# A change to a kernel

A Trainium2 kernel in raw Bass. Each change is traced through the code before it is run; then its result is given, and at the end why.

## The inputs

From the reference program:

~~~python
kernel_name = 'mk_seq_preln_d1_jaxref_r8_71cda4'
~~~

The reference program's inputs, by name, type and shape:

~~~text
L0_attn_x: float32 [16, 256, 128]
L0_attn_w_q: float32 [16, 128]
L0_attn_b_q: float32 [16]
L0_attn_w_k: float32 [16, 128]
L0_attn_b_k: float32 [16]
L0_ffn_Wqkv: float32 [6, 128, 3072]
L0_ffn_q_scale: float32 [6, 64]
L0_ffn_k_scale: float32 [6, 64]
L0_ffn_Wo: float32 [6, 1024, 128]
L0_ffn_ln_g: float32 [6, 128]
L0_ffn_ln_b: float32 [6, 128]
L0_ffn_W1: float32 [6, 128, 682]
L0_ffn_b1: float32 [6, 682]
L0_ffn_W2: float32 [6, 341, 128]
L0_ffn_b2: float32 [6, 128]
~~~

## The kernel

This version passes the check below. Parts that the changes do not touch are left out, as marked.

~~~python
from contextlib import ExitStack
import numpy as np
import concourse.bass as bass
from concourse import mybir
F32 = mybir.dt.float32
F32R = mybir.dt.float32r
BF16 = mybir.dt.bfloat16
I32 = mybir.dt.int32
ALU = mybir.AluOpType
ACT = mybir.ActivationFunctionType
AX = mybir.AxisListType
B, S, D = 16, 256, 128
E = 16
DEPTH, HEADS, DH, WIN = 6, 16, 64, 32
INNER = HEADS * DH
NW = S // WIN
HALF = DH // 2
HPG = 4
G = HEADS // HPG
FF = int(D * 4 * 2 / 3)
FCH = [min(128, FF - c * 128) for c in range((FF + 127) // 128)]
NT = B * S // 128
TPB = S // 128
RING = 2 * G
CLOCKS = DEPTH * B * G
PAIRS = B // 2
LAG_R, LAG_S, LAG_T, LAG_PV = 5, 6, 7, 8
LAG_F = 4
FU = 8
NEWTON = 14
MAGIC = float(0x5F3759DF)
LN_EPS = 1e-5
MASKED = -1e30
ORDER = [0, 2, 1, 3, 4, 6, 5, 7]
NEG = -10000.0
def constants():
# ... lines 37 to 60 left out
    c["rot"] = np.stack([np.tile(x.T, (HPG, 1)) for x in tabs], 1).astype(np.float32)
# ... lines 62 to 65 left out
CONST_NAMES = ["ident", "sel", "mean", "wmask", "rot", "cmask"]
def live(m):
    return not isinstance(m, int) or 0 <= m < CLOCKS
def wait(eng, sem, value):
    if isinstance(value, int) and value <= 0:
        return
    eng.wait_ge(sem, value)
def wait_apart(eng, sem, value, settled):
    if isinstance(value, int) and value <= 0:
        return
    if not isinstance(value, int):
        value = eng.to_reg(value)
    eng.wait_ge(settled, 1)
    eng.wait_ge(sem, value)
# ... lines 80 to 95 left out
def build(nc, a, out):
    with ExitStack() as ctx:
        def sb(name, shape, dt=F32):
            return ctx.enter_context(nc.sbuf_tensor(name, shape, dt))
        def sem(name):
            return ctx.enter_context(nc.semaphore(name))
        ps = [ctx.enter_context(nc.psum_tensor(f"bank{i}", [128, 512], F32)) for i in range(8)]
        p_qk, p_v, p_t, p_s, p_o, p_rb = ps[0:2], ps[2], ps[3], ps[4], ps[5:7], ps[7]
        x1_dram = nc.dram_tensor("x1_scratch", [128, NT, D], F32, kind="Internal").ap()
        X = sb("X", [128, B, S + 1])
# ... lines 106 to 123 left out
        probs = sb("probs", [128, 2, NW, 2 * WIN])
        pt = sb("pt", [128, 2, 4, 128])
        vring = sb("vring", [128, RING, 4, 256])
        ot = sb("ot", [128, RING, 2, S])
        f_xs = sb("f_xs", [128, S])
# ... lines 129 to 134 left out
        ident = sb("ident", [128, 128])
# ... lines 136 to 142 left out
        r_rows = sb("r_rows", [96, S], BF16)
        r_sel = sb("r_sel", [96, 2 * G, 128], BF16)
# ... lines 145 to 152 left out
        def flat(t, pattern):
            return t[:].rearrange(pattern)
# ... lines 155 to 183 left out
        W = type("Sems", (), q)
        rb = p_rb[:]
        rb2 = rb.rearrange("p (s t) -> p s t", s=2)
# ... lines 187 to 189 left out
        def _(sp):
            for c in range(4):
                sp.dma_start(x_tok[:, 8 * c:8 * c + 8, :],
                             a["L0_attn_x"].rearrange("b (t p) d -> p (b t) d", p=128)[:, 8 * c:8 * c + 8, :]
                             ).then_inc(W.x_load, 16)
            sp.dma_start(ident[:], a["ident"]).then_inc(W.cload, 16)
            sp.dma_start(sel[:], a["sel"]).then_inc(W.cload, 16)
            sp.dma_start(mean[:], a["mean"]).then_inc(W.cload, 16)
# ... lines 198 to 205 left out
            def load_rest(layer):
                sp.dma_start(w1_raw, a["L0_ffn_W1"][layer]).then_inc(W.rest_load, 16)
                sp.dma_start(w2[:, 0:2, :], a["L0_ffn_W2"][layer, 0:256, :].rearrange("(c p) d -> p c d", p=128)
                             ).then_inc(W.rest_load, 16)
                sp.dma_start(w2[0:FCH[2], 2, :], a["L0_ffn_W2"][layer, 256:FF, :]).then_inc(W.rest_load, 16)
            def load_wo(layer):
                sp.dma_start(wo[:], a["L0_ffn_Wo"][layer].rearrange("(c p) d -> p c d", p=128)
                             ).then_inc(W.wo_load, 16)
# ... lines 214 to 222 left out
            def clocks(n0, lo_c, hi_c):
                for c in range(lo_c, hi_c):
                    m = n0 + c - LAG_R
                    if not live(m):
                        continue
                    wait_apart(sp, W.r_used, m * 2 + 1, W.zeroed)
                    wait_apart(sp, W.s_done, m - 1, W.zeroed)
                    wait_apart(sp, W.spread, m * 64, W.zeroed)
                    for j in range(HPG):
                        rows = slice(HALF * j, HALF * (j + 1))
                        sp.dma_start(qbd[rows, c % 2, :, :, j, :],
                                     qr[rows, :, :].rearrange("p x (w t) -> p x w t", w=NW)).then_inc(W.spread, 16)
            clocks(0, 0, RING)
            clocks(RING, 0, RING)
            with sp.Fori(0, DEPTH - 1) as layer:
# ... lines 238 to 240 left out
                for j in range(2):
# ... lines 242 to 245 left out
                    clocks(n0, 0, 6)
                    wait_apart(sp, W.f_done, (il + (B - 1)) * FU + 1, W.zeroed)
                    load_wo(layer + 1)
                    clocks(n0, 6, RING)
                wait_apart(sp, W.f_free, (il + B) * FU + 1, W.zeroed)
                load_rest(layer + 1)
                wait_apart(sp, W.lo_ready, (layer + 2) * G, W.zeroed)
# ... lines 253 to 256 left out
            clocks(CLOCKS, 0, RING)
            sp.wait_ge(W.pv_done, 2 * CLOCKS)
            sp.wait_ge(W.x1_saved, 16)
            sp.dma_start(x1_back, x1_dram).then_inc(W.x1_loaded, 16)
# ... lines 261 to 268 left out
        def _(pe):
            mm = nc.tensor.matmul
            def split3(dst, w_hi, w_lo, x_hi, x_lo):
                mm(dst, w_lo, x_hi, start=True, stop=False)
                mm(dst, w_hi, x_lo, start=False, stop=False)
                return mm(dst, w_hi, x_hi, start=False, stop=True)
            pe.wait_ge(W.cload, 16 * CLOADS)
            with pe.Fori(0, B) as b:
# ... lines 277 to 296 left out
                for t in range(TPB):
                    for k in range(TPB):
                        ins = mm(ps[4][:, 128 * t:128 * t + 128], pt_a[:, k, 128 * t:128 * t + 128], xl[:, k, :],
                                 start=(k == 0), stop=(k == TPB - 1))
                ins.then_inc(W.a_av, 1)
            with pe.Fori(0, B) as b:
                pe.wait_ge(W.a_xl, b + (B + 1))
                for t in range(TPB):
                    ins = nc.tensor.transpose(ps[0][:, 128 * t:128 * t + 128], xl[:, t, :], ident[:])
                ins.then_inc(W.y_tr, 1)
                pe.wait_ge(W.y_out, b + 1)
# ... lines 308 to 311 left out
            def body(n0, i0, s1, s3):
                for c in range(RING):
                    n, g, h = n0 + c, c % G, c // G
                    i = i0 + h
                    proj = live(n) and s1 is not None
                    fb = i - LAG_F
                    units = fb * FU + 2 * g
                    def attend(e):
                        m = n - LAG_PV
                        if not live(m):
                            return
                        if e == 0:
                            wait(pe, W.t_out, m + 1)
                            wait(pe, W.v_out, m * 2 + 2)
                        wait(pe, W.o_out, m * 4 - 2 + 2 * e)
                        rows = slice(64 * e, 64 * e + 64)
                        for hp in range(2):
                            for t in range(4):
                                col = (hp * 4 + t) * 64
                                ins = mm(p_o[e][:, col:col + 64], vring[rows, c, t, 128 * hp:128 * hp + 128],
                                         pt[rows, c % 2, t, 64 * hp:64 * hp + 64], start=True, stop=True)
                        ins.then_inc(W.pv_done, 1)
                    def project(s):
                        wait(pe, W.rot_done, n * 4 - 2 + 2 * s)
                        xh, xl_ = xs_hi[:, h, WIN:], xs_lo[:, h, WIN:]
                        for half in range(2):
                            ins = split3(p_qk[s][:, S * half:S * half + S], qk_hi[:, g, s, half, :],
                                         qk_lo[:, g, s, half, :], xh, xl_)
                        ins.then_inc(W.qk_done, 1)
                    def values(k):
                        wait(pe, W.v_out, n * 2 + k)
                        for t in (2 * k, 2 * k + 1):
                            toks = slice(128 * (t // 2) + WIN * (t % 2), 128 * (t // 2) + WIN * (t % 2) + 128)
                            ins = split3(p_v[:, 256 * (t - 2 * k):256 * (t - 2 * k) + 256], xs_hi[:, h, toks],
                                         xs_lo[:, h, toks], v_hi[:, g, :], v_lo[:, g, :])
                        ins.then_inc(W.v_done, 1)
                    def feed(late):
                        u = 2 * g + late
                        wait(pe, W.f_free, fb * FU + u + 1)
                        if u == 0:
                            wait(pe, W.o_out, fb * (4 * G) + 4 * G)
                            if g == 0:
                                wait(pe, W.wo_load, wo_count)
                            for k in range(2 * G):
                                ins = mm(rb[:, 0:S], wo[:, k, :], ot[:, G * h + k // 2, k % 2, :],
                                         start=(k == 0), stop=(k == 2 * G - 1))
                        elif u == 1:
                            wait(pe, W.fx_ready, fb * 2 + 2)
                            ins = mm(rb[:, 0:S], mean[:], f_xs[:], start=True, stop=True)
                        elif u == 2:
                            wait(pe, W.fsq_ready, fb + 1)
                            for t in range(TPB):
                                ins = mm(rb[:, t:t + 1], f_sq[:, 128 * t:128 * t + 128], mean[:, 0:1],
                                         start=True, stop=True)
                        elif u == 3:
                            wait(pe, W.lnewton, fb * NEWTON + NEWTON)
                            for t in range(TPB):
                                for k in range(3):
                                    ins = mm(rb[:, 128 * t:128 * t + 128],
                                             rl_parts[:, k, t:t + 1].to_broadcast([128, 128]),
                                             ident_b[:], start=(k == 0), stop=(k == 2))
                        elif u < 7:
                            k = u - 4
                            wait(pe, W.fn_lo, fb + 1)
                            if k == 0:
                                wait(pe, W.w1lo_ready, w1_count)
                            for v in range(2):
                                ins = split3(rb[0:FCH[k], S * v:S * v + S], w1_hi[:, k, v, 0:FCH[k]],
                                             w1_lo[:, k, v, 0:FCH[k]], f_hi[:], f_lo[:])
                        else:
                            for k, w in enumerate(FCH):
                                ins = mm(rb[:, 0:S], w2[0:w, k, :], hid[0:w, k, :], start=(k == 0), stop=(k == 2))
                        ins.then_inc(W.f_done, 1)
                    attend(0)
                    if live(n - 1):
                        wait(pe, W.sq_done, n * 2)
                        if isinstance(units, int) and units <= 0:
                            wait(pe, W.r_used, (n - 1 - LAG_R) * 2 + 2)
                            wait(pe, W.n_copied, n - 1)
                            wait(pe, W.rt_out, (n - 2) // G)
                        else:
                            wait(pe, W.f_free, units + 1)
                        for t in range(TPB):
                            for s in range(2):
                                for half in range(2):
                                    ins = mm(rb[:, (2 * t + s) * HPG:(2 * t + s) * HPG + HPG],
                                             squares[:, s, half, 128 * t:128 * t + 128], sel[:],
                                             start=(half == 0), stop=(half == 1))
                        ins.then_inc(W.n_done, 1)
                    if proj:
                        if g == 0:
                            wait(pe, W.xs_ready, i * 2 + 2)
                        project(0)
                        values(0)
                    if g == 1 and live(n - 2):
                        wait(pe, W.newton, i * NEWTON)
                        if live(n - 1):
                            wait(pe, W.n_copied, n)
                        else:
                            wait(pe, W.f_free, units + 1)
                        for t in range(TPB):
                            ins = nc.tensor.transpose(rbb[0:96, 128 * t:128 * t + 128],
                                                      r_parts[:, t, :, :].rearrange("p k x -> p (k x)"), ident_b[:])
                        ins.then_inc(W.rt_done, 1)
                    attend(1)
                    m = n - LAG_R
                    if live(m):
                        if g == 1:
                            wait(pe, W.rt_out, i)
                        elif live(n - 1):
                            wait(pe, W.n_copied, n)
                        else:
                            wait(pe, W.f_free, units + 1)
                        for s in range(2):
                            ins = mm(rb2[:, s, :], r_sel[:, s * G + (g - LAG_R) % G, :], r_rows[:],
                                     start=True, stop=True)
                        ins.then_inc(W.r_done, 1)
                    m = n - LAG_S
                    if live(m):
                        wait(pe, W.centred, m)
                        wait(pe, W.r_used, m * 2 + 2)
                        wait(pe, W.spread, m * 64 + 64)
                        slot_k, slot_q = (c - LAG_S) % RING, (c - LAG_S + LAG_R) % 2
                        ins = mm(p_s[:], ident_b[:], wmask[:], start=True, stop=False, skip_group_check=True)
                        for w in range(NW):
                            lo = max(0, w - 1) * WIN
                            hi = (w + 1) * WIN
                            end = 2 * WIN * (ORDER.index(w) + 1)
                            dst = p_s[:, end - (hi - lo):end]
                            for half in range(2):
                                ins = mm(dst, qbd[:, slot_q, half, w, :, :].rearrange("p j t -> p (j t)"),
                                         rotated[:, slot_k, 1, half, lo:hi], start=False,
                                         stop=(w == NW - 1 and half == 1), skip_group_check=True)
                        ins.then_inc(W.s_done, 1)
                    if s3 is not None:
                        if live(n - LAG_R):
                            wait(pe, W.r_used, (n - LAG_R) * 2 + 2)
                        feed(0)
                    if proj:
                        project(1)
                    m = n - LAG_T
                    if live(m):
                        wait(pe, W.scaled, m + 1)
                        wait(pe, W.t_out, m)
                        pm = probs[:, (c - LAG_T) % 2, :, :].rearrange("p w k -> p (w k)")
                        for t in range(4):
                            ins = nc.tensor.transpose(p_t[:, 128 * t:128 * t + 128], pm[:, 128 * t:128 * t + 128],
                                                      ident[:])
                        ins.then_inc(W.t_done, 1)
                    if proj:
                        values(1)
                    if s3 is not None:
                        feed(1)
            wo_count, w1_count = 16, 1
            def reload_projection(layer):
                wait_apart(pe, W.lo_ready, (layer + 2) * G, W.zeroed)
            def reload_rest(layer):
                wait_apart(pe, W.wo_load, (layer + 2) * 16, W.zeroed)
                wait_apart(pe, W.rest_load, (layer + 2) * 48, W.zeroed)
                wait_apart(pe, W.w1lo_ready, layer + 2, W.zeroed)
            pe.wait_ge(W.wo_load, 16)
            pe.wait_ge(W.rest_load, 48)
            schedule(pe, body, reload_projection, reload_rest)
            with pe.Fori(0, B) as b:
                pe.wait_ge(W.fin_copy, b + 1)
                wait(pe, W.fin_add, b + 1)
                for t in range(TPB):
                    ins = nc.tensor.transpose(ps[0][:, 128 * t:128 * t + 128], x_fin[:, 128 * t:128 * t + 128],
                                              ident[:])
                ins.then_inc(W.fin_tr, 1)
        @block.vector
        def _(dve):
            v = nc.vector
            def inverse_root(s, y, t, parts, done, base):
                step = [0]
                def link(ins):
                    step[0] += 1
                    ins.then_inc(done, 1)
                    dve.wait_ge(done, base + step[0])
                link(v.tensor_scalar(y.bitcast(I32), s.bitcast(I32), -0.5, MAGIC, ALU.mult, ALU.add))
                for _ in range(3):
                    link(v.tensor_tensor(t, y, y, ALU.mult))
                    link(v.scalar_tensor_tensor(t, t, -0.5, s, ALU.mult, ALU.mult))
                    link(v.scalar_tensor_tensor(y, t, 1.5, y, ALU.add, ALU.mult))
                if parts is not None:
                    link(v.tensor_copy(parts[0], y))
                    link(v.tensor_tensor(t, y, parts[0], ALU.subtract))
                    link(v.tensor_copy(parts[1], t))
                    link(v.tensor_tensor(parts[2], t, parts[1], ALU.subtract))
            dve.wait_ge(W.cload, 16 * CLOADS)
            v.tensor_copy(r_sel[:], r_sel_f).then_inc(W.mask_ready, 1)
            v.tensor_copy(ident_b[:], ident[:]).then_inc(W.consts, 1)
            v.tensor_copy(wmask[:], wmask_f).then_inc(W.mask_ready, 1)
            def layer_norm(k):
# ... lines 506 to 518 left out
            def normed(b):
                return v.tensor_tensor(xl, xc_tok.rearrange("p (b t) d -> p b t d", t=TPB)[:, b, :, :],
                                       st[:, 2, :].rearrange("p (b t) -> p b t", t=TPB)[:, b, :]
                                       .unsqueeze(2).to_broadcast([128, TPB, D]), ALU.mult)
# ... lines 523 to 526 left out
            with dve.Fori(0, B) as b:
# ... lines 528 to 534 left out
                dve.wait_ge(W.a_masked, 2 * b + 2)
                v.tensor_reduce(amx, sc, AX.X, ALU.max, negate=True).then_inc(W.a_max, 1)
                dve.wait_ge(W.a_exp, 2 * b + 2)
                v.reciprocal(arec, asum).then_inc(W.a_rec, 1)
# ... lines 539 to 549 left out
            def split_projection(count):
                for g in range(G):
                    dve.wait_ge(W.hi_ready, count * (3 * G) + 3 * g + 3)
                    for s in range(2):
                        src = raw[:, INNER * s + 256 * g:INNER * s + 256 * g + 256].rearrange(
                            "p (h x f) -> p x h f", h=HPG, x=2)
                        hi = qk_hi[:, g, s, :, :].bitcast(F32).rearrange("p x (h f) -> p x h f", h=HPG)
                        lo = qk_lo[:, g, s, :, :].rearrange("p x (h f) -> p x h f", h=HPG)
                        v.tensor_tensor(lo, src, hi, ALU.subtract)
                    v.tensor_tensor(v_lo[:, g, :], raw[:, 2 * INNER + 256 * g:2 * INNER + 256 * g + 256],
                                    v_hi[:, g, :].bitcast(F32), ALU.subtract).then_inc(W.lo_ready, 1)
            def tables(layer, count):
                v.tensor_copy(qks[:], qks_all[:, layer, :]).then_inc(W.tab_ready, 1)
                dve.wait_ge(W.tab_ready, count * 9 + 1)
                for s in range(2):
                    for half in range(2):
                        v.tensor_scalar(tab[:, s, 0, half, :], rot[:, 2 * s, :], qks[:, 2 * s + half:2 * s + half + 1],
                                        None, ALU.mult).then_inc(W.tab_ready, 1)
                        v.tensor_scalar(tab[:, s, 1, half, :], rot[:, 2 * s + 1, :],
                                        qks[:, 2 * s + 1 - half:2 * s + 2 - half], -1.0 if half == 0 else 1.0,
                                        ALU.mult, ALU.mult).then_inc(W.tab_ready, 1)
                wait_apart(dve, W.tab_ready, count * 9 + 9, W.zeroed)
            def split_w1(count):
                dve.wait_ge(W.w1hi_ready, count * 6 + 6)
                for k, w in enumerate(FCH):
                    for g in range(2):
                        off = (FF if g == 0 else 0) + 128 * k
                        ins = v.tensor_tensor(w1_lo[:, k, g, 0:w], w1_raw[:, off:off + w],
                                              w1_hi[:, k, g, 0:w].bitcast(F32), ALU.subtract)
                ins.then_inc(W.w1lo_ready, 1)
            def vectors(layer, count):
                v.tensor_copy(vecs[:], vecs_all[:, layer, :]).then_inc(W.vec_ready, 1)
                wait_apart(dve, W.vec_ready, count + 1, W.zeroed)
            def shift_rest(batch, h, count):
                wait(dve, W.fc_ready, count * 2 + 2)
                for lo in (0, 64):
                    rows = slice(lo, lo + 64)
                    off = 1 - lo // 64
                    v.tensor_tensor(xs_lo[rows, h, WIN:], X[rows, batch, off:off + S],
                                    xs_hi[rows, h, WIN:].bitcast(F32), ALU.subtract).then_inc(W.xs_ready, 1)
            split_projection(0)
            tables(0, 0)
# ... lines 592 to 597 left out
            def body(n0, i0, s1, s3):
                for c in range(RING):
                    n, g, h = n0 + c, c % G, c // G
                    i = i0 + h
                    proj = live(n) and s1 is not None
                    fb = i - LAG_F
                    def turn(s):
                        wait(dve, W.sq_done, n * 2 + 1 + s)
                        wait(dve, W.added, n * 2 + s)
                        if s == 1:
                            wait(dve, W.s_done, n - RING + 1)
                        src = p_qk[s][:].rearrange("p (x t) -> p x t", x=2)
                        v.tensor_tensor(rotated[:, c, s, :, :], src, tab[:, s, 0, :, :], ALU.mult
                                        ).then_inc(W.rot_done, 1)
                        v.tensor_tensor(turned[:], src[:, ::-1, :], tab[:, s, 1, :, :], ALU.mult
                                        ).then_inc(W.rot_done, 1)
                    def feed(late):
                        u = 2 * g + late
                        pair = s3 * 2 + h
                        wait(dve, W.f_done, fb * FU + u + 1)
                        xb = X[:, pair, 1:S + 1]
                        if u == 0:
                            v.tensor_tensor(xb, rb[:, 0:S], xb, ALU.add).then_inc(W.f_free, 1)
                        elif u == 1:
                            v.tensor_tensor(f_xc[:], f_xs[:], rb[:, 0:S], ALU.subtract).then_inc(W.f_free, 1)
                        elif u == 2:
                            v.tensor_scalar(lv[:, 0, :], rb[:, 0:TPB], LN_EPS, None, ALU.add).then_inc(W.f_free, 1)
                            dve.wait_ge(W.f_free, fb * FU + 3 + 1)
                            inverse_root(lv[:, 0, :], lv[:, 1, :], lv[:, 2, :],
                                         [rl_parts[:, k, :] for k in range(3)], W.lnewton, fb * NEWTON)
                        elif u == 3:
                            v.tensor_tensor(f_xc[:], f_xc[:], rb[:, 0:S], ALU.mult).then_inc(W.f_free, 1)
                            dve.wait_ge(W.f_free, fb * FU + 4 + 1)
                            v.tensor_scalar(f_xc[:], f_xc[:], vecs[:, 0:1], vecs[:, 1:2], ALU.mult, ALU.add
                                            ).then_inc(W.fn_ready, 1)
                        elif u < 7:
                            k = u - 4
                            w = FCH[k]
                            dve.wait_ge(W.gelu_done, fb * 3 + k + 1)
                            v.scalar_tensor_tensor(hid[0:w, k, :], rb[0:w, S:2 * S], vecs[0:w, 6 + k:7 + k],
                                                   f_sq[0:w, :], ALU.add, ALU.mult).then_inc(W.f_free, 1)
                        else:
                            v.scalar_tensor_tensor(xb, rb[:, 0:S], vecs[:, 2:3], xb, ALU.add, ALU.add
                                                   ).then_inc(W.f_free, 1)
                    if live(n - 1):
                        k = HPG * ((g - 1) % G)
                        wait(dve, W.n_done, n)
                        v.tensor_scalar(norm[:, :, :, k:k + HPG],
                                        rb[:, 0:4 * HPG].rearrange("p (t s j) -> p t s j", t=TPB, s=2), 1e-24, None,
                                        ALU.max).then_inc(W.n_copied, 1)
                        if g == 0:
                            wait(dve, W.n_copied, n)
                            wait(dve, W.rt_done, i - 1)
                            two = lambda t: t[:].rearrange("p t s x -> p t (s x)")
                            inverse_root(two(norm), two(nt_y), two(nt_t), [r_parts[:, :, k, :] for k in range(3)],
                                         W.newton, (i - 1) * NEWTON)
                    if proj:
                        turn(0)
                    if g == 1 and live(n - 2):
                        wait(dve, W.rt_done, i)
                        wait(dve, W.r_done, n - LAG_R)
                        v.tensor_copy(r_rows[:], rbb[0:96, 0:S]).then_inc(W.rt_out, 1)
                    m = n - LAG_R
                    if live(m):
                        slot = (c - LAG_R) % RING
                        wait(dve, W.r_done, m + 1)
                        wait(dve, W.added, m * 2 + 2)
                        wait(dve, W.spread, m * 64)
                        for s in range(2):
                            src = rotated[:, slot, s, :, :]
                            v.tensor_tensor(qr[:] if s == 0 else src, src,
                                            rb2[:, s, :].unsqueeze(1).to_broadcast([128, 2, S]), ALU.mult
                                            ).then_inc(W.r_used, 1)
                    m = n - LAG_S
                    if live(m):
                        wait(dve, W.s_done, m + 1)
                        sc3 = p_s[:].rearrange("p (w k) -> p w k", w=NW)
                        v.tensor_reduce(top[:], sc3, AX.X, ALU.max).then_inc(W.top_done, 1)
                        wait(dve, W.top_done, m + 1)
                        wait(dve, W.t_done, m - 1)
                        v.tensor_tensor(probs[:, (c - LAG_S) % 2, :, :], sc3,
                                        top[:].unsqueeze(2).to_broadcast([128, NW, 2 * WIN]), ALU.subtract
                                        ).then_inc(W.centred, 1)
                    if s3 is not None:
                        feed(0)
                    if proj:
                        turn(1)
                    if s3 is not None:
                        feed(1)
                    if live(m):
                        slot = (c - LAG_S) % 2
                        wait(dve, W.exp_done, m + 1)
                        v.tensor_reduce(total[:, 0, :], probs[:, slot, :, :], AX.X, ALU.add).then_inc(W.summed, 1)
                        wait(dve, W.summed, m + 1)
                        wait(dve, W.scaled, m)
                        v.reciprocal(total[:, 1, :], total[:, 0, :]).then_inc(W.total_done, 1)
                    if proj and g == 2:
                        shift_rest(s1 * 2 + 1 if h == 0 else (s1 * 2 + 2) % B, 1 - h, i + 1)
            def reload_projection(layer):
                split_projection(layer + 1)
                tables(layer + 1, layer + 1)
            def reload_rest(layer):
                split_w1(layer + 1)
                vectors(layer + 1, layer + 1)
            schedule(dve, body, reload_projection, reload_rest)
            dve.wait_ge(W.x1_loaded, 16)
            xb1 = x1_back.rearrange("p (b t) d -> p b t d", t=TPB)
            with dve.Fori(0, B) as b:
                dve.wait_ge(W.fin_tr, b + 1 + 1)
                v.tensor_tensor(xb1[:, b, :, :], xb1[:, b, :, :],
                                ps[0][:, 0:S].rearrange("p (t d) -> p t d", t=TPB), ALU.add).then_inc(W.fin_add, 1)
        @block.scalar
        def _(act):
            A = nc.scalar.activation
            def copy(dst, src):
                return A(dst, src, ACT.Copy)
            def layer_norm(k):
                act.wait_ge(W.a_dve, k + 1)
                A(sq_tok, xc_tok, ACT.Square).then_inc(W.a_step, 1)
            layer_norm(0)
            act.wait_ge(W.cload, 16 * CLOADS)
            with act.Fori(0, B) as b:
                act.wait_ge(W.a_tr, b + 1)
                copy(xl_t, ps[0][:, 0:S]).then_inc(W.a_trc, 1)
                act.wait_ge(W.a_qk, b + 1)
                for s in range(2):
# ... lines 724 to 729 left out
                act.wait_ge(W.a_ptr, b + 1)
                copy(pt_a, ps[3][:].rearrange("p (k q) -> p k q", k=TPB)).then_inc(W.a_ptc, 1)
            layer_norm(1)
            act.wait_ge(W.zeroed, 1)
            with act.Fori(0, B) as b:
                act.wait_ge(W.y_tr, b + 1 + 1)
                copy(X[:, b, 1:S + 1], ps[0][:, 0:S]).then_inc(W.y_out, 1)
            def split_projection(count, done):
                act.wait_ge(W.wload, (count + 1) * 16)
                if done is not None:
                    act.wait_ge(W.v_done, done)
                for g in range(G):
                    for s in range(2):
                        src = raw[:, INNER * s + 256 * g:INNER * s + 256 * g + 256].rearrange(
                            "p (h x f) -> p x h f", h=HPG, x=2)
                        copy(qk_hi[:, g, s, :, :].rearrange("p x (h f) -> p x h f", h=HPG), src
                             ).then_inc(W.hi_ready, 1)
                    copy(v_hi[:, g, :], raw[:, 2 * INNER + 256 * g:2 * INNER + 256 * g + 256]).then_inc(W.hi_ready, 1)
            def shift_split(batch, h):
                for lo in (0, 64):
                    rows = slice(lo, lo + 64)
                    off = 1 - lo // 64
                    copy(xs_hi[rows, h, WIN:], X[rows, batch, off:off + S]).then_inc(W.fc_ready, 1)
            def split_w1(count):
                act.wait_ge(W.rest_load, (count + 1) * 48)
                for k, w in enumerate(FCH):
                    for g in range(2):
                        off = (FF if g == 0 else 0) + 128 * k
                        copy(w1_hi[:, k, g, 0:w], w1_raw[:, off:off + w]).then_inc(W.w1hi_ready, 1)
            split_projection(0, None)
            split_w1(0)
# ... lines 761 to 763 left out
            def body(n0, i0, s1, s3):
                for c in range(RING):
                    n, g, h = n0 + c, c % G, c // G
                    i = i0 + h
                    proj = live(n) and s1 is not None
                    fb = i - LAG_F
                    def square(s):
                        wait(act, W.qk_done, n * 2 + 1 + s)
                        wait(act, W.n_done, n)
                        A(squares[:, s, :, :], p_qk[s][:].rearrange("p (x t) -> p x t", x=2), ACT.Square
                          ).then_inc(W.sq_done, 1)
                    def values(k):
                        wait(act, W.v_done, n * 2 + 1 + k)
                        wait(act, W.pv_done, (n - RING) * 2 + 2)
                        copy(vring[:, c, 2 * k:2 * k + 2, :], p_v[:].rearrange("p (t d) -> p t d", t=2)
                             ).then_inc(W.v_out, 1)
                    def feed(late):
                        u = 2 * g + late
                        if u == 1:
                            wait(act, W.f_free, fb * FU + 2 + 1)
                            A(f_sq[:], f_xc[:], ACT.Square).then_inc(W.fsq_ready, 1)
                        elif 4 <= u < 7:
                            k = u - 4
                            w = FCH[k]
                            wait(act, W.f_done, fb * FU + u + 1)
                            A(f_sq[0:w, :], rb[0:w, 0:S], ACT.Gelu, bias=vecs[0:w, 3 + k:4 + k]
                              ).then_inc(W.gelu_done, 1)
                    if proj:
                        square(0)
                        values(0)
                    m = n - LAG_PV
                    if live(m):
                        wait(act, W.f_done, (i - 4) * FU + 1)
                        for e in range(2):
                            wait(act, W.pv_done, m * 2 + 1 + e)
                            for k in range(2):
                                rows = slice(64 * k, 64 * k + 64)
                                src = p_o[e][rows, :].rearrange("p (a t x) -> p a t x", t=2, x=2 * WIN)[
                                    :, :, :, WIN * k:WIN * k + WIN]
                                dst = ot[rows, c, :, :].rearrange("p a t -> p (a t)").rearrange(
                                    "p (a e t x) -> p a e t x", e=2, t=2, x=WIN)[:, :, e, :, :]
                                copy(dst, src).then_inc(W.o_out, 1)
                    if s3 is not None:
                        feed(0)
                    if proj:
                        square(1)
                    m = n - LAG_S
                    if live(m):
                        slot = (c - LAG_S) % 2
                        wait(act, W.centred, m + 1)
                        A(probs[:, slot, :, :], probs[:, slot, :, :], ACT.Exp).then_inc(W.exp_done, 1)
                    m = n - LAG_T
                    if live(m):
                        wait(act, W.t_done, m + 1)
                        wait(act, W.pv_done, m * 2 - 2)
                        copy(pt[:, (c - LAG_T) % 2, :, :], p_t[:].rearrange("p (t x) -> p t x", t=4)
                             ).then_inc(W.t_out, 1)
                    if proj:
                        values(1)
                        if g == 1:
                            wait(act, W.f_free, (i - 4) * FU + 1)
                            wait(act, W.v_done, i * (2 * G))
                            shift_split(s1 * 2 + 1 if h == 0 else (s1 * 2 + 2) % B, 1 - h)
                    if s3 is not None and g == 0:
                        wait(act, W.f_free, fb * FU + 1 + 1)
                        for lo in (0, 64):
                            rows = slice(lo, lo + 64)
                            off = 1 - lo // 64
                            copy(f_xs[rows, :], X[rows, s3 * 2 + h, off:off + S]).then_inc(W.fx_ready, 1)
                    if s3 is not None:
                        feed(1)
            def reload_projection(layer):
                split_projection(layer + 1, (layer + 1) * (2 * B * G))
            def reload_rest(layer):
                split_w1(layer + 1)
                act.wait_ge(W.vec_ready, layer + 2)
            schedule(act, body, reload_projection, reload_rest)
            act.wait_ge(W.f_free, DEPTH * B * FU + 1)
            with act.Fori(0, B) as b:
                wait(act, W.fin_tr, b + 1)
                copy(x_fin, X[:, b, 1:S + 1]).then_inc(W.fin_copy, 1)
        @block.gpsimd
        def _(pool):
            gp = nc.gpsimd
            for first in (W.f_free, W.a_av, W.y_tr, W.fin_add, W.fin_tr):
                pool.sem_inc(first, 1)
            gp.memset(X[:, :, 0:1], 0.0).then_inc(W.pool_zero, 1)
            gp.memset(xs_hi[:, :, 0:WIN].bitcast(F32), 0.0).then_inc(W.pool_zero, 1)
            gp.memset(xs_lo[:, :, 0:WIN].bitcast(F32), 0.0).then_inc(W.pool_zero, 1)
            gp.memset(qbd[:], 0.0).then_inc(W.pool_zero, 1)
            pool.wait_ge(W.pool_zero, 4)
            gp.memset(top[:], 0.0).then_inc(W.zeroed, 1)
            gp.memset(nt_t[:], 0.0).then_inc(W.consts, 1)
            gp.memset(nt_y[:], 0.0).then_inc(W.consts, 1)
            pool.wait_ge(W.consts, 3)
            def body(n0, i0, s1, s3):
                for c in range(RING):
                    n, g, h = n0 + c, c % G, c // G
                    i = i0 + h
                    proj = live(n) and s1 is not None
                    fb = i - LAG_F
                    def add(s):
                        wait(pool, W.rot_done, n * 4 + 2 + 2 * s)
                        x = rotated[:, c, s, :, :]
                        gp.tensor_tensor(x, x, turned[:], ALU.add).then_inc(W.added, 1)
                    if proj:
                        add(0)
                    if proj:
                        add(1)
                    m = n - LAG_S
                    if live(m):
                        wait(pool, W.total_done, m + 1)
                        x = probs[:, (c - LAG_S) % 2, :, :]
                        gp.tensor_tensor(x, x, total[:, 1, :].unsqueeze(2).to_broadcast([128, NW, 2 * WIN]),
                                         ALU.mult).then_inc(W.scaled, 1)
                    if s3 is not None and g == 1:
                        wait_apart(pool, W.fn_ready, fb + 1, W.zeroed)
                        gp.tensor_copy(f_hi[:], f_xc[:]).then_inc(W.fn_hi, 1)
                        wait(pool, W.fn_hi, fb + 1)
                        gp.tensor_tensor(f_lo[:], f_xc[:], f_hi[:].bitcast(F32), ALU.subtract).then_inc(W.fn_lo, 1)
            schedule(pool, body, lambda layer: None, lambda layer: None)
CLOADS = 11
_INS = ['L0_attn_x', 'L0_ffn_Wqkv', 'L0_ffn_Wo', 'L0_ffn_W1', 'L0_ffn_W2']
def lay_out(x):
# ... lines 888 to 890 left out
    got["qks"] = np.tile(np.concatenate(qks, 2), (HPG, 1, 1))
# ... lines 892 to 894 left out
    b1 = np.asarray(x["L0_ffn_b1"])
    for k, off in ((3, FF), (6, 0)):
        for c, m in enumerate(FCH):
            vecs[0:m, :, k + c] = b1[:, off + 128 * c:off + 128 * c + m].T
    got["vecs"] = vecs
    return {n: np.ascontiguousarray(v) for n, v in got.items()}
def kernel(**inputs):
# ... lines 902 to 905 left out
    nc = _bacc.Bacc("TRN2", target_bir_lowering=False, num_devices=1)
    values = {name: _np.ascontiguousarray(inputs[name]) for name in _INS}
    values.update(lay_out(inputs))
    values.update(constants())
    arrays, handles = {}, {}
    for name, value in values.items():
        arrays[f"in_{name}"] = value
        handles[name] = nc.dram_tensor(f"in_{name}", value.shape, _mybir.dt.from_np(value.dtype),
                                       kind="ExternalInput").ap()
    out = nc.dram_tensor("out_0", (B, S, D), F32, kind="ExternalOutput").ap()
# ... lines 916 to 919 left out
~~~

## The check

Each version is built for the chip and then run in the instruction-level simulator with its race detector on. The run must end, and the outputs must be finite and agree with the reference within bounds. A version can fail by a data race, a semaphore race, a deadlock, NaN or inf, wrong values, a read of memory that it has not written, or a refusal by the build. The simulator fills memory that was never written with NaN and refuses most reads of bytes that still belong to an earlier tile.

## Change 1, to the kernel above

~~~diff
--- before.py
+++ after.py
@@ -391,6 +391,8 @@
                             wait(pe, W.rt_out, (n - 2) // G)
                         else:
                             wait(pe, W.f_free, units + 1)
+                            if c == 0:
+                                wait(pe, W.r_used, (n - 1 - LAG_R) * 2 + 2)
                         for t in range(TPB):
                             for s in range(2):
                                 for half in range(2):
@@ -414,18 +416,21 @@
                                                       r_parts[:, t, :, :].rearrange("p k x -> p (k x)"), ident_b[:])
                         ins.then_inc(W.rt_done, 1)
                     attend(1)
-                    m = n - LAG_R
+                    m = n - LAG_T
                     if live(m):
-                        if g == 1:
+                        wait(pe, W.scaled, m + 1)
+                        wait(pe, W.t_out, m)
+                        pm = probs[:, (c - LAG_T) % 2, :, :].rearrange("p w k -> p (w k)")
+                        for t in range(4):
+                            ins = nc.tensor.transpose(p_t[:, 128 * t:128 * t + 128], pm[:, 128 * t:128 * t + 128],
+                                                      ident[:])
+                        ins.then_inc(W.t_done, 1)
+                    if s3 is not None:
+                        if g == 1 and live(n - 2):
                             wait(pe, W.rt_out, i)
                         elif live(n - 1):
                             wait(pe, W.n_copied, n)
-                        else:
-                            wait(pe, W.f_free, units + 1)
-                        for s in range(2):
-                            ins = mm(rb2[:, s, :], r_sel[:, s * G + (g - LAG_R) % G, :], r_rows[:],
-                                     start=True, stop=True)
-                        ins.then_inc(W.r_done, 1)
+                        feed(0)
                     m = n - LAG_S
                     if live(m):
                         wait(pe, W.centred, m)
@@ -443,24 +448,25 @@
                                          rotated[:, slot_k, 1, half, lo:hi], start=False,
                                          stop=(w == NW - 1 and half == 1), skip_group_check=True)
                         ins.then_inc(W.s_done, 1)
+                    m = n - LAG_R
+                    if live(m):
+                        if s3 is not None:
+                            wait(pe, W.f_free, units + 1 + 1)
+                        else:
+                            wait(pe, W.n_copied, n)
+                        if g == 1:
+                            wait(pe, W.rt_out, i)
+                        for s in range(2):
+                            ins = mm(rb2[:, s, :], r_sel[:, s * G + (g - LAG_R) % G, :], r_rows[:],
+                                     start=True, stop=True)
+                        ins.then_inc(W.r_done, 1)
+                    if proj:
+                        project(1)
+                    if proj:
+                        values(1)
                     if s3 is not None:
                         if live(n - LAG_R):
                             wait(pe, W.r_used, (n - LAG_R) * 2 + 2)
-                        feed(0)
-                    if proj:
-                        project(1)
-                    m = n - LAG_T
-                    if live(m):
-                        wait(pe, W.scaled, m + 1)
-                        wait(pe, W.t_out, m)
-                        pm = probs[:, (c - LAG_T) % 2, :, :].rearrange("p w k -> p (w k)")
-                        for t in range(4):
-                            ins = nc.tensor.transpose(p_t[:, 128 * t:128 * t + 128], pm[:, 128 * t:128 * t + 128],
-                                                      ident[:])
-                        ins.then_inc(W.t_done, 1)
-                    if proj:
-                        values(1)
-                    if s3 is not None:
                         feed(1)
             wo_count, w1_count = 16, 1
             def reload_projection(layer):
@@ -657,6 +663,8 @@
                         wait(dve, W.rt_done, i)
                         wait(dve, W.r_done, n - LAG_R)
                         v.tensor_copy(r_rows[:], rbb[0:96, 0:S]).then_inc(W.rt_out, 1)
+                    if s3 is not None:
+                        feed(0)
                     m = n - LAG_R
                     if live(m):
                         slot = (c - LAG_R) % RING
@@ -679,11 +687,9 @@
                                         top[:].unsqueeze(2).to_broadcast([128, NW, 2 * WIN]), ALU.subtract
                                         ).then_inc(W.centred, 1)
                     if s3 is not None:
-                        feed(0)
+                        feed(1)
                     if proj:
                         turn(1)
-                    if s3 is not None:
-                        feed(1)
                     if live(m):
                         slot = (c - LAG_S) % 2
                         wait(dve, W.exp_done, m + 1)
@@ -803,8 +809,20 @@
                                 dst = ot[rows, c, :, :].rearrange("p a t -> p (a t)").rearrange(
                                     "p (a e t x) -> p a e t x", e=2, t=2, x=WIN)[:, :, e, :, :]
                                 copy(dst, src).then_inc(W.o_out, 1)
+                    m = n - LAG_T
+                    if live(m):
+                        wait(act, W.t_done, m + 1)
+                        wait(act, W.pv_done, m * 2 - 2)
+                        copy(pt[:, (c - LAG_T) % 2, :, :], p_t[:].rearrange("p (t x) -> p t x", t=4)
+                             ).then_inc(W.t_out, 1)
                     if s3 is not None:
                         feed(0)
+                    if s3 is not None and g == 0:
+                        wait(act, W.f_free, fb * FU + 1 + 1)
+                        for lo in (0, 64):
+                            rows = slice(lo, lo + 64)
+                            off = 1 - lo // 64
+                            copy(f_xs[rows, :], X[rows, s3 * 2 + h, off:off + S]).then_inc(W.fx_ready, 1)
                     if proj:
                         square(1)
                     m = n - LAG_S
@@ -812,24 +830,12 @@
                         slot = (c - LAG_S) % 2
                         wait(act, W.centred, m + 1)
                         A(probs[:, slot, :, :], probs[:, slot, :, :], ACT.Exp).then_inc(W.exp_done, 1)
-                    m = n - LAG_T
-                    if live(m):
-                        wait(act, W.t_done, m + 1)
-                        wait(act, W.pv_done, m * 2 - 2)
-                        copy(pt[:, (c - LAG_T) % 2, :, :], p_t[:].rearrange("p (t x) -> p t x", t=4)
-                             ).then_inc(W.t_out, 1)
                     if proj:
                         values(1)
                         if g == 1:
                             wait(act, W.f_free, (i - 4) * FU + 1)
                             wait(act, W.v_done, i * (2 * G))
                             shift_split(s1 * 2 + 1 if h == 0 else (s1 * 2 + 2) % B, 1 - h)
-                    if s3 is not None and g == 0:
-                        wait(act, W.f_free, fb * FU + 1 + 1)
-                        for lo in (0, 64):
-                            rows = slice(lo, lo + 64)
-                            off = 1 - lo // 64
-                            copy(f_xs[rows, :], X[rows, s3 * 2 + h, off:off + S]).then_inc(W.fx_ready, 1)
                     if s3 is not None:
                         feed(1)
             def reload_projection(layer):
~~~

### Trace

1. Hunks in order.
 - PE, norms: at `c == 0` the else branch adds a `W.r_used` wait; bank `rb` (ps[7]).
 - PE: the LAG_T transposes (`probs` → `p_t`) and `feed(0)` move ahead of the scores. The new gate before `feed(0)` is `rt_out` or `n_copied`.
 - PE: the R broadcast (`rb2`, `r_done`) moves behind the scores, gated by `f_free` at `units + 1 + 1`, or `n_copied`, plus `rt_out` at g == 1. Then come `project(1)`, `values(1)` and `feed(1)` after `r_used`.
 - DVE: `feed(0)` moves before the `r_used` multiplies, `feed(1)` before `turn(1)`.
 - ACT: the `pt` copy goes before `feed(0)`, the `f_xs` copy before `square(1)`.
 No shape or allocation changes.

2. Bank 7, middle trip with s3 set, g = 2. PE order is norms, `feed(0)` u=4, R, `feed(1)` u=5. Norms wait `f_free` ≥ units+1. The pool's initial increment makes that mean "all units before u=4 drained", the last clock's `feed(1)` among them. That feed waited `r_used`, so the old R is read out as well. `feed(0)` waits `n_copied` ≥ n. R waits `units + 2`, which is u=4 drained. ACT also reads `rb` for gelu, but DVE waits `gelu_done` before its own read and increment. `feed(1)` waits `r_used` at (n-5)*2+2. Each occupant is closed by its last reader.

3. g == 1 adds the 96-row transposes. They wait `n_copied` ≥ n; `feed(0)` then waits `rt_out` ≥ i, incremented by the copy of `rbb`. R waits `rt_out` again, so `r_rows` is fresh. DVE overwrites `r_rows` only after `r_done` ≥ n-5, broadcasts through clock n-6, issued one trip earlier. No cycle.

4. First trips, s3 None, n < 16. At n=5, g=1: R waits `n_copied` 5 and `rt_out` 1, both DVE work ahead of the multiply. At n=6 the norms have units = -20, so the integer branch waits `r_used` 2. At n=15 units is -2, the same branch. At the first clock with feeds, n=16, units is 0: an integer takes the first branch; a register takes the else branch, where `f_free` ≥ 1 proves nothing about the preceding R. Does that leave R of clock 15 unprotected? The added `c == 0` wait is (16-1-5)*2+2 = 22, exactly the multiplies through clock 10. Closed. At n=17 units is 2, and `feed(1)` already waited.

5. Last trips, n=384..399. n=384 has norms, since clock 383 is live. At n=385 norms are gone; transposes wait `f_free` units+1 and `feed(0)` waits `rt_out`. At 386..388 `feed(0)` relies on its own `f_free` wait, and R on units+2. After 388 R ends and `live(n - LAG_R)` drops the `r_used` wait.

6. Could the early transposes hang? At n they need `scaled` ≥ n-6, clock n-7, produced by the pool in trip n-1 after DVE's `total_done` there. DVE trip n-1 needs only PE work of n-1: `feed(1)`, then `project(1)` through ACT's `square(1)`. PE has issued those. `p_t` reuse waits `t_out` n-7, copied in ACT's trip n-1. `pt` waits `pv_done` 2m-2, two clocks back, matching its two slots. DVE overwrites `probs` after `t_done` n-7, covering clock n-8.

7. Cycle through the feeds at g = 0: ACT's attention copies wait `f_done` fb*8+1, which is `feed(0)`. Does PE need those copies first? `attend(1)` waits `o_out` 4(n-8), the previous clock's copies; transposes need trip n-1. No. ACT's `f_xs` waits `f_free` fb*8+2 from DVE's early `feed(0)`; PE `feed(1)` waits `fx_ready`, and `project(1)` is already issued for `square(1)`.

8. DVE `feed(1)` now precedes `turn(1)`. PE reaches `feed(1)` through `project(1)` (`rot_done` 4n, the previous `turn(1)`), `values(1)` (`v_out` 2n+1, ACT `values(0)`), and `r_used`, earlier on DVE. At g=1 it also needs `lnewton`: 1+9+4 = 14 links, done in `feed(0)`. Nothing waits on this trip's `turn(1)`. u=2 needs `fsq_ready` from the preceding ACT trip; u=4 needs `fn_lo` from the pool's preceding trip.

9. Scores no longer follow R of the same clock; they use clock n-6, whose `r_used` and `spread` they wait for. `qr` reuse still waits `spread` m*64. Slot n%8 in `turn(1)` waits `s_done` n-7, covering clock n-8.

10. `schedule` is partly hidden, but each unit keeps its clock, so reload counts keep their meaning. The Trainium skill's PSUM page says different engines must not touch one bank and quadrant at once; the riskiest access is R into bank 7 straight after `feed(0)`, closed by `wait(pe, W.f_free, units + 1 + 1)`. No fault was found; the forecast is a pass.

Verdict before the run: it passes the check (chance of passing: 88 in 100).

### Result

The version passed the check.

## Why change 1 passed

A near version failed with a data race:

~~~text
PsumBankConflict: PSUM bank conflict (core 0): PE WRITE(bank7) and the earlier DVE READ(bank7) both use PSUM bank 7, partitions 0-31, and nothing orders them: the earlier instruction is DVE instruction #379 and engine PE is only synchronized with DVE instructions through #375.
Prior Instruction I-6663 : DVE TensorTensor out=[dt.float32@rotated_set+2560:[[8192, 128], [1, 512]]] in=[dt.float32@rotated_set+2560:[[8192, 128], [1, 512]], dt.float32@bank7_set+256:[[512, 128], [0, 2], [1, 256]]] op=AluOpType.mult  update:S[r_used]++1
[cut]
~~~

From that version to this one:

~~~diff
--- before.py
+++ after.py
@@ -392,4 +392,6 @@
                         else:
                             wait(pe, W.f_free, units + 1)
+                            if c == 0:
+                                wait(pe, W.r_used, (n - 1 - LAG_R) * 2 + 2)
                         for t in range(TPB):
                             for s in range(2):
~~~

The weak point is the first clock with feeds, n = 16. Its norm matmuls write bank 7 after the broadcast of clock 15. In trip 15 `s3` is None, so no `feed(1)` has waited `r_used`, and `f_free` ≥ 1 is already met by the pool's `sem_inc`. The added `wait(pe, W.r_used, (n - 1 - LAG_R) * 2 + 2)` asks for 22, which is both multiplies of m = 10.

The near version lacks only that wait. Its message names a DVE multiply that reads bank 7 and works on `rotated_set+2560` = 2*1024 + 512: slot 2, s = 1, in place. That fits m = 10 in trip 15. The PE write is likely the n = 16 norms; its instruction is not printed.

The original kernel needed no such line. `attend(0)` at n = 16 waits `t_out` 9, and ACT's `pt` copy then stood behind `Exp`, which waits `centred` 10, issued on DVE after those multiplies. Change 1 moves that copy ahead of `Exp`, which removes this order.

From n = 17 on, `feed(1)` has already waited `r_used`. The rule comes from the message, and the Trainium skill's PSUM page agrees: two engines must not touch one bank and quadrant at once.

On a chip. No chip run of this version is shown, and a pass in the simulator leaves that open.

The trace in hindsight. The forecast was right. Step 4 decided it: it asked whether clock 15's broadcast stays unprotected and closed it with the added wait at 22, the very line the near version lacks.

Step 8 is false in "Nothing waits on this trip's `turn(1)`": Pool's `add(1)` in the same trip waits `rot_done` n*4 + 4, the second increment of that `turn(1)`. The order of `feed(1)` does not depend on that.

Step 4 left open whether `units` is an integer or a register at n = 16. The near version's failure likely settles it as the register, since the integer branch waits `r_used` 22 itself. Step 10 called `schedule` partly hidden, but its definition is left out altogether, so the trip structure it rested on is not shown. Step 10 also named the broadcast after `feed(0)` as riskiest rather than the n = 16 norms.

To carry over. When a copy moves ahead of another instruction on its engine, check which later waits on that copy's semaphore also ordered the moved-past instruction's inputs, and recheck the first trip where a pipeline stage starts.
